# Limit on the number of indirect DMAs in flight in the GpSimd token scatter and gather

A Trainium2 kernel in raw Bass, reviewed for correctness before it was run.

## The reference

~~~python
import numpy as np
import jax
import jax.numpy as jnp
def _softmax(x, axis=-1):
    return jax.nn.softmax(x, axis=axis)
def _gelu(x):
    return jax.nn.gelu(x, approximate=True)
def _silu(x):
    return jax.nn.silu(x)
def _sigmoid(x):
    return jax.nn.sigmoid(x)
def _layernorm(x, axis=-1, eps=1e-05):
    m = jnp.mean(x, axis=axis, keepdims=True)
    v = jnp.var(x, axis=axis, keepdims=True)
    return (x - m) / jnp.sqrt(v + eps)
def _scatter_add(tgt, idx, src, axis=0):
    return tgt.at[idx].add(src)
def _segment_sum(src, seg, n):
    return jax.ops.segment_sum(src, seg, n)
kernel_name = 'mk_macaron_d1_jaxref_r8_ffa20f'
def setup_inputs(seed: int=0):
    np.random.seed(seed)
    _w = jnp.asarray
    def _L0_attn_setup():
        import jax, jax.numpy as jnp
        import numpy as np
        B, S, E, H = (2, 256, 128, 16)
        D = E // H
        key = jax.random.key(seed)
        ks = jax.random.split(key, 8)
        hidden_states = jax.random.normal(ks[0], (B, S, E), dtype=jnp.float32)
        Wq = jax.random.normal(ks[1], (E, E), dtype=jnp.float32) * 0.02
        Wk = jax.random.normal(ks[2], (E, E), dtype=jnp.float32) * 0.02
        Wv = jax.random.normal(ks[3], (E, E), dtype=jnp.float32) * 0.02
        bq = jnp.zeros((E,), jnp.float32)
        bk = jnp.zeros((E,), jnp.float32)
        bv = jnp.zeros((E,), jnp.float32)
        eye = jnp.eye(E, dtype=jnp.float32)
        Wfq = eye + jax.random.normal(ks[4], (E, E), dtype=jnp.float32) * 0.02
        Wfk = eye + jax.random.normal(ks[5], (E, E), dtype=jnp.float32) * 0.02
        bfq = jnp.zeros((E,), jnp.float32)
        bfk = jnp.zeros((E,), jnp.float32)
        return dict(hidden_states=hidden_states, Wq=Wq, bq=bq, Wk=Wk, bk=bk, Wv=Wv, bv=bv, Wfq=Wfq, bfq=bfq, Wfk=Wfk, bfk=bfk)
    _L0_attn_in = _L0_attn_setup()
    def _L0_ffn_setup():
        import jax, jax.numpy as jnp
        import numpy as np
        E = 32
        K = 4
        H = 128
        F = 128
        LIMIT = 7.0
        ALPHA = 1.702
        EPS = 1e-05
        def _rmsnorm(x, scale):
            t = x * jax.lax.rsqrt(jnp.mean(x * x, axis=-1, keepdims=True) + EPS)
            return t * scale
        def _swiglu(h):
            glu = jnp.minimum(h[..., ::2], LIMIT)
            lin = jnp.clip(h[..., 1::2], -LIMIT, LIMIT)
            return glu * jax.nn.sigmoid(ALPHA * glu) * (lin + 1.0)
        key = jax.random.key(seed)
        ks = jax.random.split(key, 8)
        B, S = (1, 128)
        x = jax.random.normal(ks[0], (B, S, H), dtype=jnp.float32)
        norm_scale = jnp.ones((H,), dtype=jnp.float32)
        gate_w = jax.random.normal(ks[1], (E, H), dtype=jnp.float32) * 0.02
        gate_b = jnp.zeros((E,), dtype=jnp.float32)
        w1 = jax.random.normal(ks[2], (E, 2 * F, H), dtype=jnp.float32) * 0.02
        b1 = jnp.zeros((E, 2 * F), dtype=jnp.float32)
        w2 = jax.random.normal(ks[3], (E, H, F), dtype=jnp.float32) * 0.02
        b2 = jnp.zeros((E, H), dtype=jnp.float32)
        return {'x': x, 'norm_scale': norm_scale, 'gate_w': gate_w, 'gate_b': gate_b, 'w1': w1, 'b1': b1, 'w2': w2, 'b2': b2}
    _L0_ffn_in = _L0_ffn_setup()
    _d = {'L0_attn_hidden_states': _L0_attn_in['hidden_states'], 'L0_attn_Wq': _L0_attn_in['Wq'], 'L0_attn_bq': _L0_attn_in['bq'], 'L0_attn_Wk': _L0_attn_in['Wk'], 'L0_attn_bk': _L0_attn_in['bk'], 'L0_attn_Wv': _L0_attn_in['Wv'], 'L0_attn_bv': _L0_attn_in['bv'], 'L0_attn_Wfq': _L0_attn_in['Wfq'], 'L0_attn_bfq': _L0_attn_in['bfq'], 'L0_attn_Wfk': _L0_attn_in['Wfk'], 'L0_attn_bfk': _L0_attn_in['bfk'], 'L0_ffn_norm_scale': _L0_ffn_in['norm_scale'], 'L0_ffn_gate_w': _L0_ffn_in['gate_w'], 'L0_ffn_gate_b': _L0_ffn_in['gate_b'], 'L0_ffn_w1': _L0_ffn_in['w1'], 'L0_ffn_b1': _L0_ffn_in['b1'], 'L0_ffn_w2': _L0_ffn_in['w2'], 'L0_ffn_b2': _L0_ffn_in['b2']}
    _x0 = _d['L0_attn_hidden_states']
    _d['L0_attn_hidden_states'] = jax.random.normal(jax.random.fold_in(jax.random.key(seed), 1), (16, 256, 128), dtype=_x0.dtype)
    del _x0
    return _d
def reference(L0_attn_hidden_states, L0_attn_Wq, L0_attn_bq, L0_attn_Wk, L0_attn_bk, L0_attn_Wv, L0_attn_bv, L0_attn_Wfq, L0_attn_bfq, L0_attn_Wfk, L0_attn_bfk, L0_ffn_norm_scale, L0_ffn_gate_w, L0_ffn_gate_b, L0_ffn_w1, L0_ffn_b1, L0_ffn_w2, L0_ffn_b2):
    def _L0_attn_ref(hidden_states, Wq, bq, Wk, bk, Wv, bv, Wfq, bfq, Wfk, bfk):
        import jax, jax.numpy as jnp
        import numpy as np
        B, S, E, H = (2, 256, 128, 16)
        D = E // H
        b, s, e = hidden_states.shape
        d = e // H
        q = jax.nn.softmax((hidden_states @ Wq.T + bq) @ Wfq.T + bfq, axis=-1)
        k = jax.nn.softmax((hidden_states @ Wk.T + bk) @ Wfk.T + bfk, axis=-1)
        v = hidden_states @ Wv.T + bv
        split = lambda t: t.reshape(b, s, H, d).transpose(0, 2, 1, 3)
        q, k, v = (split(q), split(k), split(v))
        scores = jnp.einsum('bhsd,bhtd->bhst', q, k)
        probs = scores / jnp.sum(scores, axis=-1, keepdims=True)
        ctx = jnp.einsum('bhst,bhtd->bhsd', probs, v)
        return ctx.transpose(0, 2, 1, 3).reshape(b, s, e)
    def _L0_ffn_ref(x, norm_scale, gate_w, gate_b, w1, b1, w2, b2):
        import jax, jax.numpy as jnp
        import numpy as np
        E = 32
        K = 4
        H = 128
        F = 128
        LIMIT = 7.0
        ALPHA = 1.702
        EPS = 1e-05
        def _rmsnorm(x, scale):
            t = x * jax.lax.rsqrt(jnp.mean(x * x, axis=-1, keepdims=True) + EPS)
            return t * scale
        def _swiglu(h):
            glu = jnp.minimum(h[..., ::2], LIMIT)
            lin = jnp.clip(h[..., 1::2], -LIMIT, LIMIT)
            return glu * jax.nn.sigmoid(ALPHA * glu) * (lin + 1.0)
        B, S, _ = x.shape
        t = _rmsnorm(x, norm_scale)
        g = t @ gate_w.T + gate_b
        tf = t.reshape(-1, H)
        gf = g.reshape(-1, E)
        T = tf.shape[0]
        vals, idx = jax.lax.top_k(gf, K)
        w = jax.nn.softmax(vals, axis=-1)
        combine = jnp.zeros((T, E), dtype=tf.dtype).at[jnp.arange(T)[:, None], idx].add(w)
        h1 = jnp.einsum('th,efh->tef', tf, w1) + b1
        h = _swiglu(h1)
        hw = h * combine[:, :, None]
        out = jnp.einsum('tef,ehf->th', hw, w2) + combine @ b2
        return x + out.reshape(B, S, H)
    x = L0_attn_hidden_states
    x = x + 0.5 * _L0_ffn_ref(_layernorm(x, axis=-1), L0_ffn_norm_scale, L0_ffn_gate_w, L0_ffn_gate_b, L0_ffn_w1, L0_ffn_b1, L0_ffn_w2, L0_ffn_b2)
    x = x + _L0_attn_ref(_layernorm(x, axis=-1), L0_attn_Wq, L0_attn_bq, L0_attn_Wk, L0_attn_bk, L0_attn_Wv, L0_attn_bv, L0_attn_Wfq, L0_attn_bfq, L0_attn_Wfk, L0_attn_bfk)
    x = x + 0.5 * _L0_ffn_ref(_layernorm(x, axis=-1), L0_ffn_norm_scale, L0_ffn_gate_w, L0_ffn_gate_b, L0_ffn_w1, L0_ffn_b1, L0_ffn_w2, L0_ffn_b2)
    return x
_drawn_inputs = setup_inputs
def setup_inputs(seed=0):
    import zlib
    import numpy as np
    out = dict(_drawn_inputs(seed))
    spreads = {'L0_attn_bq': (0.0, 0.1),
     'L0_attn_bk': (0.0, 0.1),
     'L0_attn_bv': (0.0, 0.1),
     'L0_attn_bfq': (0.0, 0.1),
     'L0_attn_bfk': (0.0, 0.1),
     'L0_ffn_norm_scale': (1.0, 0.2),
     'L0_ffn_gate_b': (0.0, 0.1),
     'L0_ffn_b1': (0.0, 0.1),
     'L0_ffn_b2': (0.0, 0.1)}
    factors = {}
    for name, (base, spread) in spreads.items():
        noise = np.random.default_rng([zlib.crc32(name.encode()), seed]).standard_normal(out[name].shape)
        drawn = base * np.exp(spread * noise) if base else spread * noise
        out[name] = jnp.asarray(drawn.astype(out[name].dtype))
    for name, factor in factors.items():
        out[name] = (out[name] * factor).astype(out[name].dtype)
    return out
~~~

## The kernel before

This version passed the check below.

Parts that the change does not touch are left out, as marked.

~~~python
from contextlib import ExitStack
import concourse.bass as bass
from concourse import mybir
P = 128
H = 128
NTOK = 4096
NTILE = NTOK // P
NCHUNK = 2
CT = NTILE // NCHUNK
NE = 32
TOPK = 4
PAIRS = CT * TOPK
GT = 4
EW = 3 * H
ST = -(-(CT * TOPK + NE - 1) // (2 * GT)) * 2 * GT
NG = ST // GT
GW = GT * H
SLOTS = ST * P
NB = CT // 2
NHEAD = 16
HD = H // NHEAD
EPS = 1e-5
LIMIT = 7.0
NPHASE = 2 * NCHUNK
NRG = CT // GT
CG = 4
NCG = CT // CG
KVW = H + NHEAD
NGF = NCHUNK * NG
COMB_A = NGF - CT
COMB_B = 2
CTB = CT * 5 // 8
STORE_LAG = 5
ALU = mybir.AluOpType
ACT = mybir.ActivationFunctionType
F32 = mybir.dt.float32
BF16 = mybir.dt.bfloat16
I32 = mybir.dt.int32
U32 = mybir.dt.uint32
X_AXIS = mybir.AxisListType.X
def sweep(eng, lead, n, tail, body, cut=None, late=None, steps=2):
    for k in range(lead):
        body(k, k % 2, k // 2)
    for first, stop, run in ((lead, cut or n, body), (cut or n, n, late)):
        if first < stop:
            assert (stop - first) % steps == 0 and first % 2 == 0
            with eng.Fori(0, (stop - first) // steps) as i:
                for j in range(steps):
                    run(i * steps + (first + j), j % 2, i * (steps // 2) + (first + j) // 2)
    for k in range(n, n + tail):
        (late or body)(k, k % 2, k // 2)
def live(k, lag, n):
    return not isinstance(k, int) or 0 <= k - lag < n
def wait_count(eng, sem, count):
    if not isinstance(count, int) or count > 0:
        eng.wait_ge(sem, count)
def build(nc, x, wq, bq, wk, bk, wvT, bv, wfqT, bfq, wfkT, bfk,
          nscale, gwT, gate_b, w12T, b1, b2, out, xs, ys):
    with ExitStack() as ctx:
        def sb(name, shape, dt=F32):
            return ctx.enter_context(nc.sbuf_tensor(name, shape, dt))
        def sem(name):
            return ctx.enter_context(nc.semaphore(name))
        X = sb("X", [P, NTILE * H])
        U = sb("U", [P, NTILE * H])
        W = sb("W", [P, NE * EW])
        YG = sb("YG", [P, PAIRS, H])
        xrow = sb("xrow", [P, 2, GW])
        xT = sb("xT", [P, 2, GW])
        glulin = sb("glulin", [P, 2, 2, GW])
        glu, lin = glulin[:, 0], glulin[:, 1]
        swish = sb("swish", [P, 2, GW])
        hid = sb("hid", [P, 2, GW])
        hidT = sb("hidT", [P, 2, GW])
        yrow = sb("yrow", [P, 2, GW])
        ident = sb("ident", [P, P])
        centre = sb("centre", [P, P])
        overH = sb("overH", [3, P], BF16)
        before = sb("before", [P, P], BF16)
        ones = sb("ones", [P, P], BF16)
        parts_on = sb("parts_on", [96, P], BF16)
        expert_no = sb("expert_no", [P, NE], BF16)
        slot_no = sb("slot_no", [NE, ST])
        steps128 = sb("steps128", [NE, CT])
        ends = sb("ends", [NE, NE], BF16)
        starts128 = sb("starts128", [NE, NE], BF16)
        headblock = sb("headblock", [P, H])
        headcol = sb("headcol", [P, NHEAD])
        scale_col = sb("scale_col", [P, 1])
        gw = sb("gw", [P, NE])
        gb_f = sb("gb_f", [96, NE])
        gb_r = sb("gb_r", [96, NE])
        gb_p = sb("gb_p", [96, NE], BF16)
        b1_f = sb("b1_f", [96, 2 * H])
        b1_r = sb("b1_r", [96, 2 * H])
        b1_p = sb("b1_p", [96, 2 * H], BF16)
        b1_3 = sb("b1_3", [3, NE * 2 * H], BF16)
        b2_s = sb("b2_s", [P, H])
        wq_s = sb("wq_s", [P, H])
        wk_s = sb("wk_s", [P, H])
        wfq_s = sb("wfq_s", [P, H])
        wfk_s = sb("wfk_s", [P, H])
        bqk_s = sb("bqk_s", [P, 2])
        qkvW = sb("qkvW", [P, 3 * H])
        abias_f = sb("abias_f", [96, 3 * H])
        abias_r = sb("abias_r", [96, 3 * H])
        abias_p = sb("abias_p", [96, 3 * H], BF16)
        st = sb("st", [P, NTILE * 6])
        sum2 = sb("sum2", [P, CT])
        dif = sb("dif", [P, CT])
        var = sb("var", [P, CT])
        vq = sb("vq", [P, 2 * CT])
        rs = sb("rs", [P, 2 * CT])
        nshift = sb("nshift", [P, CT])
        bscale = sb("bscale", [P, CT])
        bshift = sb("bshift", [P, CT])
        tT = xT
        top = sb("top", [P, CT * 8])
        topi = sb("topi", [P, CT * 8], U32)
        chosen = sb("chosen", [P, NCHUNK * PAIRS * NE], BF16)
        place = sb("place", [P, PAIRS * NE])
        mask = sb("mask", [P, CT * NE], BF16)
        counts = sb("counts", [NE, 1])
        over = sb("over", [NE, CT])
        ntiles = sb("ntiles", [NE, 1], BF16)
        span = sb("span", [NE, 1])
        ended = sb("ended", [NE, ST], BF16)
        eid = sb("eid", [1, NCHUNK * ST], I32)
        base = sb("base", [P, NE])
        where = sb("where", [P, CT * NE])
        pos = sb("pos", [P, PAIRS], I32)
        pos_a = sb("pos_a", [P, PAIRS], I32)
        pos_b = sb("pos_b", [P, PAIRS], I32)
        row = sb("row", [P, NCHUNK * PAIRS], I32)
        dlog = sb("dlog", [P, PAIRS])
        elog = sb("elog", [P, PAIRS])
        esum = sb("esum", [P, CT])
        erec = sb("erec", [P, CT])
        wtop = sb("wtop", [P, NCHUNK * PAIRS])
        arow = sb("arow", [P, 2, 2 * H])
        aT = hidT[:, 0].rearrange("p (s n) -> p s n", s=2)
        nmax = sb("nmax", [P, 2, 4])
        esm = swish[:].rearrange("p s (a h) -> p s a h", a=4)
        ssum = sb("ssum", [P, 2, 4])
        vext = sb("vext", [P, 2, 2, H + 2])
        qT = hidT[:, 1].rearrange("p (s n) -> p s n", s=2)
        kvd = sb("kvd", [P, 2, KVW])
        drec = sb("drec", [P, 2, NHEAD])
        ctxs = sb("ctxs", [P, 2, H])
        PS = ctx.enter_context(nc.psum_tensor("PS", [P, 8, 512], F32))
        TP = [PS[:, 0, :], PS[:, 1, :]]
        H1 = [PS[:, 2:4, :].rearrange("p a n -> p (a n)"), PS[:, 4:6, :].rearrange("p a n -> p (a n)")]
        HT = PS[:, 6, :]
        YP = PS[:, 7, :]
        LOG = [PS[:, 2, 0:GT * NE], PS[:, 5, 0:GT * NE]]
        RANK = PS[:, 3, :]
        CNT = PS[0:NE, 4, 0:1]
        SPAN = PS[0:NE, 4, 2:3]
        BASE = PS[:, 4, 4:4 + NE]
        EID = PS[0:1, 4, 64:64 + ST]
        KV = PS[:, 6, 0:H + 2]
        CTX = PS[:, 7, 0:2 * KVW].rearrange("p (a n) -> p a n", a=2)
        x_loaded = [sem(f"x_loaded{g}") for g in range(NRG)]
        x_rest_loaded = sem("x_rest_loaded")
        router_loaded = sem("router_loaded")
        b_loaded = sem("b_loaded")
        attn_loaded = sem("attn_loaded")
        w_loaded = sem("w_loaded")
        zero_ready = sem("zero_ready")
        filled = [sem(f"filled{c}") for c in range(NCHUNK)]
        const_step = sem("const_step")
        chain = sem("chain")
        stats_done = [sem(f"stats_done{c}") for c in range(NCHUNK)]
        var_ready = sem("var_ready")
        std_ready = sem("std_ready")
        norm_ready = sem("norm_ready")
        u_done = sem("u_done")
        u2_done = sem("u2_done")
        res_ready = sem("res_ready")
        base_done = sem("base_done")
        weighted = sem("weighted")
        b2_turned = sem("b2_turned")
        b2_copied = sem("b2_copied")
        b2_done = sem("b2_done")
        b2_added = sem("b2_added")
        uT_done = sem("uT_done")
        tT_done = sem("tT_done")
        logits_done = sem("logits_done")
        top_done = sem("top_done")
# ... lines 190 to 199 left out
        route_done = sem("route_done")
        scattered = [sem(f"scattered{c}") for c in range(NCHUNK)]
        xrow_loaded = [sem(f"xrow_loaded{r}") for r in range(2)]
        x_turned = sem("x_turned")
# ... lines 204 to 213 left out
        yrow_stored = [sem(f"yrow_stored{r}") for r in range(2)]
        gathered = [sem(f"gathered{r}") for r in range(2)]
        combined = sem("combined")
        fold_done = sem("fold_done")
        fold_copied = sem("fold_copied")
        bias_ready = sem("bias_ready")
        centre_ready = sem("centre_ready")
        shift_done = sem("shift_done")
        w_ready = sem("w_ready")
        b1_spread = sem("b1_spread")
        arow_ready = sem("arow_ready")
        a_turned = sem("a_turned")
        aT_ready = sem("aT_ready")
        qkv_done = sem("qkv_done")
        nmax_ready = sem("nmax_ready")
        esm_ready = sem("esm_ready")
        v_copied = sem("v_copied")
        q_turned = sem("q_turned")
        qT_ready = sem("qT_ready")
        kv_done = sem("kv_done")
        kvd_ready = sem("kvd_ready")
        ctx_done = sem("ctx_done")
        drec_ready = sem("drec_ready")
        ctxs_ready = sem("ctxs_ready")
        srec_ready = sem("srec_ready")
        attn_done = sem("attn_done")
        based = sem("based")
        out_stored = sem("out_stored")
        x_v = x.rearrange("(c t p) h -> c p t h", c=NCHUNK, p=P)
        out_v = out.rearrange("(g t p) h -> g p t h", t=CG, p=P)
        xs_v = [a.rearrange("(g p q) h -> g p (q h)", p=P, q=GT) for a in xs]
        ys_v = [a.rearrange("(g p q) h -> g p (q h)", p=P, q=GT) for a in ys]
        zero = YG[:, 0:PAIRS // 2, :].rearrange("p a h -> p (a h)")
        ZW = PAIRS // 2 * H
        NZ = SLOTS * H // (P * ZW)
        assert NZ * P * ZW == SLOTS * H
        NROUTER, NB12, NATTN, NW = 3, 3 + TOPK, 7 + 3, 1
        NCONST = 20
        def w1_pair(k):
            return W[:, bass.ds(k * (2 * EW), 2 * EW)].rearrange("p (e n) -> p e n", n=EW)[:, :, 0:2 * H]
        block = ctx.enter_context(nc.Block())
        @block.sync
        def _(sp):
            for g in range(NRG):
                t = slice(g * GT, (g + 1) * GT)
                sp.dma_start(X[:, g * GW:(g + 1) * GW].rearrange("p (t h) -> p t h", h=H), x_v[0][:, t])\
                    .then_inc(x_loaded[g], 16)
            sp.dma_start(scale_col[:], nscale).then_inc(router_loaded, 16)
            sp.dma_start(gw[:], gwT).then_inc(router_loaded, 16)
            sp.dma_start(gb_f[:], gate_b.partition_broadcast(96)).then_inc(router_loaded, 16)
            for r in range(3):
                sp.dma_start(b1_f[NE * r:NE * r + NE, :], b1).then_inc(b_loaded, 16)
            for k in range(TOPK):
                sp.dma_start(b2_s[NE * k:NE * k + NE, :], b2).then_inc(b_loaded, 16)
            sp.wait_ge(zero_ready, 1)
            for c in range(NCHUNK):
                for z in range(NZ):
                    sp.dma_start(xs[c].rearrange("(z p a) h -> z p (a h)", z=NZ, p=P)[z], zero)\
                        .then_inc(filled[c], 16)
                if c == 0:
                    for d in range(1, NCHUNK):
                        sp.dma_start(X[:, d * CT * H:(d + 1) * CT * H].rearrange("p (t h) -> p t h", h=H),
                                     x_v[d]).then_inc(x_rest_loaded, 16)
                    sp.dma_start(W[:], w12T).then_inc(w_loaded, 16)
                    for dst, src in ((wq_s, wq), (wk_s, wk), (wfq_s, wfqT), (wfk_s, wfkT)):
                        sp.dma_start(dst[:], src).then_inc(attn_loaded, 16)
                    sp.dma_start(qkvW[:, 2 * H:3 * H], wvT).then_inc(attn_loaded, 16)
                    sp.dma_start(bqk_s[:, 0:1], bq).then_inc(attn_loaded, 16)
                    sp.dma_start(bqk_s[:, 1:2], bk).then_inc(attn_loaded, 16)
                    for n, src in enumerate((bfq, bfk, bv)):
                        sp.dma_start(abias_f[:, n * H:(n + 1) * H], src.partition_broadcast(96)).then_inc(attn_loaded, 16)
            sp.wait_ge(bias_ready, 2)
            for q in range(3):
                sp.dma_start(b1_3[q:q + 1, :].rearrange("o (e n) -> o e n", n=2 * H), b1_p[NE * q:NE * q + NE, :])\
                    .then_inc(b1_spread, 16)
            def experts(f):
                def load(c, k, r):
                    wait_count(sp, x_turned, k + (f * NGF + c * NG - 1))
                    sp.dma_start(xrow[:, r, :], xs_v[c][bass.ds(k, 1)].rearrange("g p n -> (g p) n"))\
                        .then_inc(xrow_loaded[r], 16)
                def store(c, k, r):
                    sp.wait_ge(yrow_ready, k + (f * NGF + c * NG + 1))
                    sp.dma_start(ys_v[c][bass.ds(k, 1)].rearrange("g p n -> (g p) n"), yrow[:, r, :])\
                        .then_inc(yrow_stored[r], 16)
                lead = STORE_LAG + 1
                for c in range(NCHUNK):
                    sp.wait_ge(scattered[c], 16 * PAIRS * (f + 1))
                    for k in range(lead):
                        load(c, k, k % 2)
                        if k >= STORE_LAG:
                            store(c, k - STORE_LAG, (k - STORE_LAG) % 2)
                        elif c:
                            store(c - 1, NG + k - STORE_LAG, (k - STORE_LAG) % 2)
                    with sp.Fori(0, (NG - lead) // 2) as i:
                        for r in range(2):
                            load(c, i * 2 + (lead + r), r)
                            store(c, i * 2 + (lead + r - STORE_LAG), (r + STORE_LAG) % 2)
                for k in range(NG - STORE_LAG, NG):
                    store(NCHUNK - 1, k, k % 2)
            for f in range(2):
                experts(f)
            for c in range(NCHUNK):
                for g in range(NCG):
                    sp.wait_ge(b2_added, NCHUNK * NRG + c * NRG + (g + 1) * CG // GT)
                    sp.wait_ge(combined, PAIRS * (NCHUNK + c) + CG * TOPK * (g + 1))
                    t = c * CT + g * CG
                    sp.dma_start(out_v[c * NCG + g], X[:, t * H:(t + CG) * H].rearrange("p (t h) -> p t h", h=H))\
                        .then_inc(out_stored, 16)
            sp.wait_ge(out_stored, 16 * NCHUNK * NCG)
        @block.gpsimd
        def _(pool):
            made = [0]
            def step(ins):
                made[0] += 1
                ins.then_inc(const_step, 1)
            g = nc.gpsimd
            step(g.memset(ident[:], 0.0))
            step(g.memset(before[:], 1.0))
            step(g.memset(centre[:], -1.0 / H))
            step(g.memset(overH[:], 1.0 / H))
            step(g.memset(ends[:], 1.0))
            step(g.memset(starts128[:], 128.0))
            step(g.memset(headblock[:], 1.0))
            step(g.memset(headcol[:], 1.0))
            step(g.memset(ones[:], 1.0))
            step(g.iota(expert_no[:], [[1, NE]], base=0, channel_multiplier=0, allow_small_or_imprecise_dtypes=True))
            step(g.iota(slot_no[:], [[1, ST]], base=0, channel_multiplier=0, allow_small_or_imprecise_dtypes=True))
            step(g.iota(steps128[:], [[P, CT]], base=0, channel_multiplier=0, allow_small_or_imprecise_dtypes=True))
            pool.wait_ge(const_step, made[0])
            step(g.affine_select(out=ident[:], in_=ident[:], compare_op=ALU.not_equal, fill=1.0, base=0,
                                 pattern=[[-1, P]], channel_multiplier=1))
            step(g.affine_select(out=before[:], in_=before[:], compare_op=ALU.is_ge, fill=0.0, base=-1,
                                 pattern=[[1, P]], channel_multiplier=-1))
            step(g.affine_select(out=ends[:], in_=ends[:], compare_op=ALU.is_ge, fill=0.0,
                                 base=0, pattern=[[1, NE]], channel_multiplier=-1))
            step(g.affine_select(out=starts128[:], in_=starts128[:], compare_op=ALU.is_ge, fill=0.0,
                                 base=-1, pattern=[[1, NE]], channel_multiplier=-1))
            hb = headblock[:].rearrange("p (b d) -> p b d", d=HD)
            step(g.affine_select(out=hb, in_=hb, compare_op=ALU.is_ge, fill=0.0,
                                 base=0, pattern=[[-HD, NHEAD], [0, HD]], channel_multiplier=1))
            step(g.affine_select(out=headcol[:], in_=headcol[:], compare_op=ALU.is_ge, fill=0.0,
                                 base=0, pattern=[[-HD, NHEAD]], channel_multiplier=1))
            pool.wait_ge(const_step, made[0])
            step(g.affine_select(out=hb, in_=hb, compare_op=ALU.is_ge, fill=0.0,
                                 base=HD - 1, pattern=[[HD, NHEAD], [0, HD]], channel_multiplier=-1))
            step(g.affine_select(out=headcol[:], in_=headcol[:], compare_op=ALU.is_ge, fill=0.0,
                                 base=HD - 1, pattern=[[HD, NHEAD]], channel_multiplier=-1))
            assert made[0] == NCONST
            g.memset(YG[:, 0:PAIRS // 2, :], 0.0).then_inc(zero_ready, 1)
            def scatter(ph):
                c = ph % NCHUNK
                pool.wait_ge(u_done, CT // 2 * (ph + 1))
                pool.wait_ge(u2_done, CT // 2 * (ph + 1))
                pool.wait_ge(rows_ready, CT * ph + GT)
                if ph < NCHUNK:
                    pool.wait_ge(filled[c], 16 * NZ)
                for t in range(CT):
                    if t and t % GT == 0:
                        pool.wait_ge(rows_ready, CT * ph + t + GT)
                    for k in range(TOPK):
                        i = c * PAIRS + t * TOPK + k
                        pool.indirect_dma_start(
                            out=xs[c], out_offset=bass.IndirectOffsetOnAxis(ap=row[:, i:i + 1], axis=0),
                            in_=U[:, (c * CT + t) * H:(c * CT + t + 1) * H], in_offset=None,
                        ).then_inc(scattered[c], 16)
            def gather(ph):
                c = ph % NCHUNK
                for r in range(2):
                    pool.wait_ge(yrow_stored[r], 16 * (NG // 2) * (ph + 1))
                if ph == 0:
                    for d in range(NCHUNK):
                        pool.wait_ge(filled[d], 16 * NZ)
                for t in range(CT):
                    if ph and t % CG == 0:
                        pool.wait_ge(combined, PAIRS * (ph - 1) + TOPK * (t + CG))
                    wait_count(pool, gathered[t % 2], 16 * TOPK * ((ph * CT + t) // 2))
                    for k in range(TOPK):
                        i = c * PAIRS + t * TOPK + k
                        pool.indirect_dma_start(
                            out=YG[:, t * TOPK + k, :], out_offset=None,
                            in_=ys[c], in_offset=bass.IndirectOffsetOnAxis(ap=row[:, i:i + 1], axis=0),
                        ).then_inc(gathered[t % 2], 16)
            for f in range(2):
                for c in range(NCHUNK):
                    scatter(f * NCHUNK + c)
                for c in range(NCHUNK):
                    gather(f * NCHUNK + c)
        @block.scalar
        def _(act):
            a = nc.scalar
            def normalise(n):
                act.wait_ge(var_ready, n + 1)
                a.activation(vq[:], vq[:], ACT.Sqrt).then_inc(std_ready, 1)
            def route(ph, n):
                c = ph % NCHUNK
                normalise(n)
                act.wait_ge(norm_ready, n + 1)
                if ph >= NCHUNK:
                    act.wait_ge(scattered[c], 16 * PAIRS * (ph // NCHUNK))
                def rows(first, stop):
                    for t in range(first, stop):
                        i = (c * CT + t) * H
                        a.activation(U[:, i:i + H], X[:, i:i + H], ACT.Identity, scale=rs[:, CT + t:CT + t + 1],
                                     bias=nshift[:, t:t + 1]).then_inc(u_done, 1)
                rows(0, GT + 2)
                if ph == 0:
                    act.wait_ge(router_loaded, 16 * NROUTER)
                for q in range(NRG):
                    Q = ph * NRG + q
                    act.wait_ge(uT_done, Q + 1)
                    wait_count(act, logits_done, Q - 1)
                    a.activation(tT[:, q % 2, :], TP[q % 2], ACT.Copy, scale=scale_col[:, 0:1]).then_inc(tT_done, 1)
                    if q == 0:
                        rows(GT + 2, CT // 2)
                act.wait_ge(res_ready, ph + 1)
                for t in range(CT):
                    xt = X[:, (c * CT + t) * H:(c * CT + t + 1) * H]
                    if t < CT // 2:
                        act.wait_ge(u_done, CT // 2 * ph + t + 1)
                    else:
                        act.wait_ge(u2_done, CT // 2 * (ph - 1) + t + 1)
                    a.activation(xt, xt, ACT.Identity, scale=bscale[:, t:t + 1], bias=bshift[:, t:t + 1])\
                        .then_inc(base_done, 1)
                act.wait_ge(dlog_ready, ph + 1)
                a.activation(elog[:], dlog[:], ACT.Exp).then_inc(elog_ready, 1)
            def experts(f):
                g0 = f * NGF
                def step(k, r, m):
                    s = 1 - r
                    if live(k, 0, NGF):
                        act.wait_ge(x_turned, k + (g0 + 1))
                        wait_count(act, h1_done, k + (g0 - 1))
                        a.activation(xT[:, r, :], TP[r], ACT.Copy, bias=1.0).then_inc(xT_ready, 1)
                    if live(k, 4, NGF):
                        act.wait_ge(y_done, k + (g0 - 3))
                        wait_count(act, yrow_stored[r], (m + (g0 // 2 - 2)) * 16)
                        a.activation(yrow[:, r, :], YP, ACT.Copy).then_inc(yrow_ready, 1)
                    if live(k, 3, NGF):
                        act.wait_ge(hid_turned, k + (g0 - 2))
                        wait_count(act, y_done, k + (g0 - 4))
                        a.activation(hidT[:, s, :], HT, ACT.Copy).then_inc(hidT_ready, 1)
                    if live(k, 1, NGF):
                        act.wait_ge(glu_ready, k + g0)
                        wait_count(act, hid_ready, k + (g0 - 2))
                        a.activation(swish[:, s, :], glu[:, s, :], ACT.Gelu_apprx_sigmoid).then_inc(swish_ready, 1)
                sweep(act, 8, NGF, 4, step, steps=4)
            def attention(c, n):
                n0 = c * NB
                normalise(n)
                act.wait_ge(norm_ready, n + 1)
                def norm_rows(k, s):
                    wait_count(act, a_turned, k + (n0 - 1))
                    for i in range(2):
                        t = k * 2 + i
                        a.activation(arow[:, s, i * H:(i + 1) * H], X[:, bass.ds((t + c * CT) * H, H)], ACT.Identity,
                                     scale=rs[:, bass.ds(t, 1)], bias=nshift[:, bass.ds(t, 1)]).then_inc(arow_ready, 1)
                def step(k, r, m):
                    s = 1 - r
                    if live(k, -1, NB):
                        norm_rows(k + 1, s)
                    if live(k, 0, NB):
                        act.wait_ge(a_turned, k + (n0 + 1))
                        wait_count(act, qkv_done, k + (n0 - 1))
                        a.activation(aT[:, r, :], PS[:, 0, 0:2 * H], ACT.Copy).then_inc(aT_ready, 1)
                    if live(k, 2, NB):
                        act.wait_ge(q_turned, k + (n0 - 1))
                        wait_count(act, ctx_done, k + (n0 - 3))
                        a.activation(qT[:, r, :], PS[:, 1, 0:2 * H], ACT.Copy).then_inc(qT_ready, 1)
                    if live(k, 1, NB):
                        act.wait_ge(nmax_ready, k + n0)
                        wait_count(act, kv_done, k + (n0 - 2))
                        for i in range(4):
                            a.activation(esm[:, s, i, :], PS[:, 2 + 2 * s + i // 2, (i % 2) * H:(i % 2 + 1) * H], ACT.Exp,
                                         bias=nmax[:, s, i:i + 1], accum_out=ssum[:, s, i:i + 1]).then_inc(esm_ready, 1)
                    if c == 0 and live(k, 1, NB):
                        act.wait_ge(srec_ready, k + n0)
                        for i in range(2):
                            a.activation(vext[:, s, i, 0:H], PS[:, 2 + 2 * s + i, 2 * H:3 * H], ACT.Copy,
                                         scale=vext[:, s, i, H:H + 1]).then_inc(v_copied, 1)
                norm_rows(0, 0)
                sweep(act, 4, NB - 2, 5, step)
            for c in range(NCHUNK):
                route(c, c)
            def shifted_w1(k, r, m):
                act.wait_ge(shift_done, k + 1)
                a.activation(w1_pair(k), PS[:, 2 + r, :].rearrange("p (e n) -> p e n", e=2), ACT.Copy).then_inc(w_ready, 1)
            sweep(act, 0, NE // 2, 0, shifted_w1)
            def add_b2(f):
                for n in range(f * NCHUNK * NRG, (f + 1) * NCHUNK * NRG):
                    act.wait_ge(b2_turned, n + 1)
                    wait_count(act, b2_done, n - 1)
                    a.activation(xT[:, n % 2, :], TP[n % 2], ACT.Copy).then_inc(b2_copied, 1)
            add_b2(0)
            experts(0)
            for c in range(NCHUNK):
                attention(c, NCHUNK + 2 * c)
                route(NCHUNK + c, NCHUNK + 2 * c + 1)
            experts(1)
            add_b2(1)
        @block.vector
        def _(dve):
            v = nc.vector
            linked = [0]
            def link(ins):
                linked[0] += 1
                ins.then_inc(chain, 1)
                dve.wait_ge(chain, linked[0])
            def stats(t, c):
                v.bn_stats(st[:, bass.ds(t * 6, 6)], X[:, bass.ds(t * H, H)]).then_inc(stats_done[c], 1)
            def normalise(c, done, n, rows):
                dve.wait_ge(stats_done[c], CT * done)
                s6 = st[:, c * CT * 6:(c + 1) * CT * 6].rearrange("p (t s) -> p s t", s=6)
                linked[0] += 2
                v.tensor_tensor(sum2[:], s6[:, 1, :], s6[:, 4, :], ALU.add).then_inc(chain, 1)
                v.tensor_tensor(dif[:], s6[:, 1, :], s6[:, 4, :], ALU.subtract).then_inc(chain, 1)
                link(v.tensor_tensor(var[:], s6[:, 2, :], s6[:, 5, :], ALU.add))
                link(v.scalar_tensor_tensor(dif[:], dif[:], 0.25, dif[:], ALU.mult, ALU.mult))
                link(v.scalar_tensor_tensor(var[:], var[:], 1.0 / H, dif[:], ALU.mult, ALU.add))
                link(v.tensor_scalar(vq[:, 0:CT], var[:], EPS, None, ALU.add))
                v.scalar_tensor_tensor(vq[:, CT:2 * CT], vq[:, 0:CT], EPS, var[:], ALU.mult, ALU.add)\
                    .then_inc(var_ready, 1)
                dve.wait_ge(std_ready, n + 1)
                link(v.reciprocal(rs[:], vq[:]))
                v.scalar_tensor_tensor(nshift[:], sum2[:], -0.5, rs[:, rows], ALU.mult, ALU.mult)\
                    .then_inc(norm_ready, 1)
            def route(ph, n, between=None):
                c = ph % NCHUNK
                normalise(c, 1 if ph < NCHUNK else 3, n, slice(CT, 2 * CT))
                link(v.tensor_scalar(bscale[:], rs[:, 0:CT], 0.5, 1.0, ALU.mult, ALU.add))
                v.scalar_tensor_tensor(bshift[:], sum2[:], -0.25, rs[:, 0:CT], ALU.mult, ALU.mult).then_inc(res_ready, 1)
                dve.wait_ge(norm_ready, n + 1)
                if ph >= NCHUNK:
                    dve.wait_ge(scattered[c], 16 * PAIRS * (ph // NCHUNK))
                for t in range(CT // 2, CT):
                    i = (c * CT + t) * H
# ... lines 549 to 556 left out
                for q in range(NRG):
                    Q = ph * NRG + q
# ... lines 559 to 608 left out
                def slots_to_rows(first, stop):
# ... lines 610 to 613 left out
                    link(v.tensor_scalar(pos_b[:, pr], pos[:, pr], 9, 9, ALU.logical_shift_right, ALU.logical_shift_left))
                    v.tensor_tensor(row[:, c * PAIRS + first * TOPK:c * PAIRS + stop * TOPK], pos_a[:, pr], pos_b[:, pr],
                                    ALU.bitwise_or).then_inc(rows_ready, stop - first)
                def tile_experts():
# ... lines 618 to 636 left out
                def weights():
# ... lines 638 to 640 left out
                    link(v.reciprocal(erec[:], esum[:]))
                    link(v.scalar_tensor_tensor(wtop[:, c * PAIRS:(c + 1) * PAIRS].rearrange("p (t k) -> p t k", k=TOPK),
                                                el, 0.5, erec[:].rearrange("p (t o) -> p t o", o=1).broadcast_to(tk),
                                                ALU.mult, ALU.mult))
# ... lines 645 to 652 left out
            class Combine:
                def __init__(self, t, r, m, c, f):
                    self.t, self.r, self.m, self.c, self.f, self.ph = t, r, m, c, f, f * NCHUNK + c
                def add(self, j):
                    t, base = self.t, PAIRS * self.ph
                    if j == 0:
                        dve.wait_ge(gathered[self.r], (self.m + (self.ph * CT // 2 + 1)) * (16 * TOPK))
                    else:
                        dve.wait_ge(combined, t * TOPK + (base + j))
                    xt = X[:, bass.ds(t * H + self.c * CT * H, H)]
                    v.scalar_tensor_tensor(xt, YG[:, bass.ds(t * TOPK + j, 1), :].rearrange("p o h -> p (o h)"),
                                           wtop[:, bass.ds(t * TOPK + (self.c * PAIRS + j), 1)], xt,
                                           ALU.mult, ALU.add).then_inc(combined, 1)
                def stats(self):
                    dve.wait_ge(combined, self.t * TOPK + (PAIRS * self.ph + TOPK))
                    stats(self.t + self.c * CT, self.c)
            def experts(f, beside=()):
# ... lines 670 to 705 left out
            def combine(ph, first, stop):
                c = ph % NCHUNK
                dve.wait_ge(b2_added, (ph + 1) * NRG)
                for t0 in range(first, stop, 2):
                    for r in range(2):
                        dve.wait_ge(gathered[r], 16 * TOPK * ((ph * CT + t0) // 2 + 1))
                    for k in range(TOPK):
                        for t in (t0, t0 + 1):
                            if k:
                                dve.wait_ge(combined, PAIRS * ph + TOPK * t0 + 2 * (k - 1) + t % 2 + 1)
                            xt = X[:, (c * CT + t) * H:(c * CT + t + 1) * H]
                            w = c * PAIRS + t * TOPK + k
                            v.scalar_tensor_tensor(xt, YG[:, t * TOPK + k, :], wtop[:, w:w + 1], xt,
                                                   ALU.mult, ALU.add).then_inc(combined, 1)
                    if ph < NCHUNK:
                        for t in (t0, t0 + 1):
                            dve.wait_ge(combined, PAIRS * ph + TOPK * (t0 + 2) - 2 + t % 2 + 1)
                            stats(c * CT + t, c)
            def attention(c, n, beside=None):
# ... lines 725 to 1029 left out
def kernel(L0_attn_hidden_states, L0_attn_Wq, L0_attn_bq, L0_attn_Wk, L0_attn_bk, L0_attn_Wv, L0_attn_bv,
# ... lines 1031 to 1053 left out
    for name, a in laid:
        a = np.ascontiguousarray(a)
        arrays["in_" + name] = a
        args.append(nc.dram_tensor("in_" + name, a.shape, mybir.dt.from_np(a.dtype), kind="ExternalInput").ap())
    out = nc.dram_tensor("out", (NTOK, H), F32, kind="ExternalOutput").ap()
    xs = [nc.dram_tensor(f"xs{c}", (SLOTS, H), F32, kind="Internal").ap() for c in range(NCHUNK)]
    ys = [nc.dram_tensor(f"ys{c}", (SLOTS, H), F32, kind="Internal").ap() for c in range(NCHUNK)]
# ... lines 1061 to 1064 left out
~~~

## The change

The change bounds how many row scatters and row gathers the GpSimd queue keeps outstanding. A constant `FLY = 2` sets the window: before each indirect DMA the queue waits until the transfer two places earlier is counted on its completion semaphore. The existing semaphores `scattered[c]` and `gathered[t % 2]` are reused. The consumers' waits for whole batches stay as they were.

~~~diff
--- before.py
+++ after.py
@@ -30,8 +30,9 @@
 COMB_A = NGF - CT
 COMB_B = 2
 CTB = CT * 5 // 8
 STORE_LAG = 5
+FLY = 2
 ALU = mybir.AluOpType
 ACT = mybir.ActivationFunctionType
 F32 = mybir.dt.float32
 BF16 = mybir.dt.bfloat16
@@ -371,8 +372,11 @@
                     if t and t % GT == 0:
                         pool.wait_ge(rows_ready, CT * ph + t + GT)
                     for k in range(TOPK):
                         i = c * PAIRS + t * TOPK + k
+                        n = t * TOPK + k
+                        if n >= FLY:
+                            pool.wait_ge(scattered[c], 16 * (PAIRS * (ph // NCHUNK) + n + 1 - FLY))
                         pool.indirect_dma_start(
                             out=xs[c], out_offset=bass.IndirectOffsetOnAxis(ap=row[:, i:i + 1], axis=0),
                             in_=U[:, (c * CT + t) * H:(c * CT + t + 1) * H], in_offset=None,
                         ).then_inc(scattered[c], 16)
@@ -388,8 +392,12 @@
                         pool.wait_ge(combined, PAIRS * (ph - 1) + TOPK * (t + CG))
                     wait_count(pool, gathered[t % 2], 16 * TOPK * ((ph * CT + t) // 2))
                     for k in range(TOPK):
                         i = c * PAIRS + t * TOPK + k
+                        n = t * TOPK + k - FLY
+                        if n >= 0:
+                            pool.wait_ge(gathered[n // TOPK % 2],
+                                         16 * (TOPK * ((ph * CT + n // TOPK) // 2) + n % TOPK + 1))
                         pool.indirect_dma_start(
                             out=YG[:, t * TOPK + k, :], out_offset=None,
                             in_=ys[c], in_offset=bass.IndirectOffsetOnAxis(ap=row[:, i:i + 1], axis=0),
                         ).then_inc(gathered[t % 2], 16)
~~~

## The check

The check is the build for the chip, then a run in the instruction-level simulator with its race detector on. The run must end, and the outputs must be finite and agree with the reference within bounds. The ways it can end:

A. it passes
B. a data race: two accesses to the same memory (SBUF, PSUM or DRAM) that nothing orders, a PSUM bank conflict among them
C. a semaphore race: a wait that different increments can meet, or an increment or clear that is not ordered with a wait and can change what the wait sees
D. deadlock or hang: instructions wait on each other for ever, whether the build finds the cycle, the simulator stops, or the run times out
E. NaN or inf turns up in an output or on the way
F. wrong values: finite, but they differ from the reference by more than the check allows
G. a read of memory that was never written or still holds another tile's data, or an access out of bounds
H. the build refuses the kernel: no space, an operand or instruction that the hardware rules do not allow, or a check of the builder such as low-precision accumulation
I. the chip stops the program with an error

## The review, before the run

Only the Pool program changes. No tensor, index, shape, dtype or arithmetic differs, so the questions are semaphore counts, progress, and whether each new wait has one meaning.

**Counts, scatter.** `PAIRS` is 64. Each `scattered[c]` receives 64 × 16 per FFN pass, and `ph // NCHUNK` is the number of earlier passes on that chunk. Before transfer `n` the wait is 16 × (64f + n − 1). By then 64f + n transfers have been issued on that semaphore. The target is reachable and never exceeds what was issued.

**Counts, gather.** `CT` is 16, so each parity gets 8 tiles per phase, 32 × 16 per semaphore. For the transfer two places back, tile t' = n // 4, the target is 16 × (4 × (8·ph + t' // 2) + n % 4 + 1). This is the correct cumulative index on `gathered[t' % 2]`. At a phase start `n` is negative twice and no wait is added. The existing `wait_count` still covers slot parity, so the window is merely looser there.

**Progress.** Every new wait is on transfers Pool has already issued, and those need nothing further from Pool. No new cycle appears through `rows_ready`, `combined` or `yrow_stored`. A hang is unlikely.

**Data ordering.** Scatter reads of U are still guarded by `u_done`, `u2_done` and `rows_ready`. Reads of `xs` still follow `sp.wait_ge(scattered[c], 16 * PAIRS * (f + 1))`. Reuse of U still follows a full-pass wait on ScalarE and VectorE. Reuse of YG still follows `combined`, and its readers still wait for whole batches of 16 × TOPK. The new waits protect no data, so values, NaN and uninitialised reads are unaffected.

**What each new wait means.** This is the least trusted place. Take scatter with f = 0.
- Transfers 0 and 1 are issued with no wait and both increment `scattered[c]`.
- Before transfer 2, Pool waits for 16 × (0 + 2 + 1 − 2) = 16. The two in flight can supply 32.
- The 16 can come from transfer 0, from transfer 1, or from a mixture of their engines.
- Before transfer 3 the target is 32, with 0, 1 and 2 possibly still in flight, since the earlier wait did not prove 0 finished.

This repeats for every `n` from 2 to 63.

The gather has the same shape. At t = 0, k = 2 it waits for `gathered[0] >= 16` with transfers 0 and 1 both incrementing `gathered[0]`. At k = 3 it waits for 32 with three issued, and at t = 1, k = 0 for 48 with four. Only t = 1, k = 1 reaches the unambiguous 64. Splitting by tile parity does not separate the four transfers of one tile.

The Trainium skill's page "DMA: Bandwidth & Descriptors" says a DMA's 16 increments come from engines that finish independently. It also says issue order on one queue does not order completion, and that two in-flight DMAs sharing a semaphore can satisfy a wait meant for the first. Issuing both from Pool is therefore no defence.

**How the old code avoided this.** It never waits at an intermediate count with several unordered DMAs on the semaphore.
- `x_loaded` is one semaphore per group.
- `xrow_loaded[r]` and `yrow_stored[r]` hold one transfer each.
- `scattered[c]` is waited on only at the full 64 × 16 of a pass.
- `gathered[r]` is waited on only at a whole tile, and `wait_count(pool, gathered[t % 2], ...)` holds back the next batch of that parity.

The new waits are the first to break that discipline. A race detector should report the wait on `scattered[0]` in the first scatter phase, even though the result would probably be numerically right. A pass requires the checker to treat completions on the Pool queue as FIFO.

**Build.** `FLY` is a module constant, `n` is local, and wait targets are Python integers. There is no space or operand change.

Chances: A 0.10, B 0.02, C 0.83, D 0.02, E 0.005, F 0.01, G 0.005, H 0.01, I 0.00.

Forecast: C.

## The result

The version failed with a semaphore race.

~~~text
SemaphoreRace: Pool (I-443) waits for semaphore $143 scattered0 >= 16, which can be met by Pool (I-437) (incremented it to 16) and also by Pool (I-440) (incremented it to 32): on hardware the wait may pass after either.
~~~

## The repair

A later version passed the same check. Against the failing version:

~~~diff
--- before.py
+++ after.py
@@ -25,19 +25,18 @@
 NRG = CT // GT
 CG = 4
 NCG = CT // CG
 KVW = H + NHEAD
 NGF = NCHUNK * NG
 COMB_A = NGF - CT
 COMB_B = 2
 CTB = CT * 5 // 8
 STORE_LAG = 5
-FLY = 2
 ALU = mybir.AluOpType
 ACT = mybir.ActivationFunctionType
 F32 = mybir.dt.float32
 BF16 = mybir.dt.bfloat16
 I32 = mybir.dt.int32
 U32 = mybir.dt.uint32
 X_AXIS = mybir.AxisListType.X
 def sweep(eng, lead, n, tail, body, cut=None, late=None, steps=2):
     for k in range(lead):
@@ -142,18 +141,19 @@
         aT = hidT[:, 0].rearrange("p (s n) -> p s n", s=2)
         nmax = sb("nmax", [P, 2, 4])
         esm = swish[:].rearrange("p s (a h) -> p s a h", a=4)
         ssum = sb("ssum", [P, 2, 4])
         vext = sb("vext", [P, 2, 2, H + 2])
         qT = hidT[:, 1].rearrange("p (s n) -> p s n", s=2)
         kvd = sb("kvd", [P, 2, KVW])
         drec = sb("drec", [P, 2, NHEAD])
         ctxs = sb("ctxs", [P, 2, H])
+        spread = sb("spread", [P, 2 * H])
         PS = ctx.enter_context(nc.psum_tensor("PS", [P, 8, 512], F32))
         TP = [PS[:, 0, :], PS[:, 1, :]]
         H1 = [PS[:, 2:4, :].rearrange("p a n -> p (a n)"), PS[:, 4:6, :].rearrange("p a n -> p (a n)")]
         HT = PS[:, 6, :]
         YP = PS[:, 7, :]
         LOG = [PS[:, 2, 0:GT * NE], PS[:, 5, 0:GT * NE]]
         RANK = PS[:, 3, :]
         CNT = PS[0:NE, 4, 0:1]
         SPAN = PS[0:NE, 4, 2:3]
@@ -234,18 +234,19 @@
         kv_done = sem("kv_done")
         kvd_ready = sem("kvd_ready")
         ctx_done = sem("ctx_done")
         drec_ready = sem("drec_ready")
         ctxs_ready = sem("ctxs_ready")
         srec_ready = sem("srec_ready")
         attn_done = sem("attn_done")
         based = sem("based")
         out_stored = sem("out_stored")
+        rested = sem("rested")
         x_v = x.rearrange("(c t p) h -> c p t h", c=NCHUNK, p=P)
         out_v = out.rearrange("(g t p) h -> g p t h", t=CG, p=P)
         xs_v = [a.rearrange("(g p q) h -> g p (q h)", p=P, q=GT) for a in xs]
         ys_v = [a.rearrange("(g p q) h -> g p (q h)", p=P, q=GT) for a in ys]
         zero = YG[:, 0:PAIRS // 2, :].rearrange("p a h -> p (a h)")
         ZW = PAIRS // 2 * H
         NZ = SLOTS * H // (P * ZW)
         assert NZ * P * ZW == SLOTS * H
         NROUTER, NB12, NATTN, NW = 3, 3 + TOPK, 7 + 3, 1
@@ -355,58 +356,59 @@
             step(g.affine_select(out=headcol[:], in_=headcol[:], compare_op=ALU.is_ge, fill=0.0,
                                  base=0, pattern=[[-HD, NHEAD]], channel_multiplier=1))
             pool.wait_ge(const_step, made[0])
             step(g.affine_select(out=hb, in_=hb, compare_op=ALU.is_ge, fill=0.0,
                                  base=HD - 1, pattern=[[HD, NHEAD], [0, HD]], channel_multiplier=-1))
             step(g.affine_select(out=headcol[:], in_=headcol[:], compare_op=ALU.is_ge, fill=0.0,
                                  base=HD - 1, pattern=[[HD, NHEAD]], channel_multiplier=-1))
             assert made[0] == NCONST
             g.memset(YG[:, 0:PAIRS // 2, :], 0.0).then_inc(zero_ready, 1)
+            rests = [0]
+            def rest():
+                wait_count(pool, rested, rests[0])
+                rests[0] += 1
+                g.memset(spread[:], 0.0).then_inc(rested, 1)
             def scatter(ph):
                 c = ph % NCHUNK
                 pool.wait_ge(u_done, CT // 2 * (ph + 1))
                 pool.wait_ge(u2_done, CT // 2 * (ph + 1))
                 pool.wait_ge(rows_ready, CT * ph + GT)
                 if ph < NCHUNK:
                     pool.wait_ge(filled[c], 16 * NZ)
                 for t in range(CT):
                     if t and t % GT == 0:
                         pool.wait_ge(rows_ready, CT * ph + t + GT)
                     for k in range(TOPK):
                         i = c * PAIRS + t * TOPK + k
-                        n = t * TOPK + k
-                        if n >= FLY:
-                            pool.wait_ge(scattered[c], 16 * (PAIRS * (ph // NCHUNK) + n + 1 - FLY))
                         pool.indirect_dma_start(
                             out=xs[c], out_offset=bass.IndirectOffsetOnAxis(ap=row[:, i:i + 1], axis=0),
                             in_=U[:, (c * CT + t) * H:(c * CT + t + 1) * H], in_offset=None,
                         ).then_inc(scattered[c], 16)
+                        rest()
             def gather(ph):
                 c = ph % NCHUNK
                 for r in range(2):
                     pool.wait_ge(yrow_stored[r], 16 * (NG // 2) * (ph + 1))
                 if ph == 0:
                     for d in range(NCHUNK):
                         pool.wait_ge(filled[d], 16 * NZ)
                 for t in range(CT):
                     if ph and t % CG == 0:
                         pool.wait_ge(combined, PAIRS * (ph - 1) + TOPK * (t + CG))
                     wait_count(pool, gathered[t % 2], 16 * TOPK * ((ph * CT + t) // 2))
                     for k in range(TOPK):
                         i = c * PAIRS + t * TOPK + k
-                        n = t * TOPK + k - FLY
-                        if n >= 0:
-                            pool.wait_ge(gathered[n // TOPK % 2],
-                                         16 * (TOPK * ((ph * CT + n // TOPK) // 2) + n % TOPK + 1))
                         pool.indirect_dma_start(
                             out=YG[:, t * TOPK + k, :], out_offset=None,
                             in_=ys[c], in_offset=bass.IndirectOffsetOnAxis(ap=row[:, i:i + 1], axis=0),
                         ).then_inc(gathered[t % 2], 16)
+                        if ph < NPHASE - 1:
+                            rest()
             for f in range(2):
                 for c in range(NCHUNK):
                     scatter(f * NCHUNK + c)
                 for c in range(NCHUNK):
                     gather(f * NCHUNK + c)
         @block.scalar
         def _(act):
             a = nc.scalar
             def normalise(n):
~~~

## Which parts matter

Each of these was run through the same check:

- only the part of the repair at lines 151 to 151 (from `PS = ctx.enter_context(nc.psum_tensor("PS", [P, 8, 512], F32))`) of the failing version: failed with a semaphore race, as before
- only the part of the repair at lines 376 to 378 (from `n = t * TOPK + k`) of the failing version: failed with a semaphore race ("SemaphoreRace: Pool (I-841) waits for semaphore $160 gathered0 >= 16, which can be met by Pool (I-835) (incremented it to 16) and also by Pool (I-838) (incremented it to 32): on hardware the wait may pass after either.")
- the repair without its part at lines 34 to 34 (from `FLY = 2`) of the failing version: passed the check
- the repair without its part at lines 383 to 383 (from `def gather(ph):`) of the failing version: passed the check

## Why

**The fault.** Both new waits ask for an intermediate count on a semaphore that several unfinished DMAs increment. In the scatter the line is:

`pool.wait_ge(scattered[c], 16 * (PAIRS * (ph // NCHUNK) + n + 1 - FLY))`

In phase 0, `ph // NCHUNK` is 0 and `FLY` is 2, so the target is 16 × (n − 1). A target of 16 on `scattered[0]` therefore occurs only at `n = 2`. The message's wait `scattered0 >= 16` is the one placed before the third transfer.

The order of events is as follows.
1. Transfers 0 and 1 are issued with no window wait, because `n >= FLY` is false. Each carries `.then_inc(scattered[c], 16)`.
2. Pool then waits for 16, while the two transfers together supply 32.
3. Nothing orders the completion of transfer 0 before that of transfer 1. Either can meet the wait, so it does not prove that transfer 0 is done.

The tool says this: I-437 "incremented it to 16" and I-440 "incremented it to 32". Later trips have the same form, with n transfers issued and a wait for n − 1 of them.

**The gather has the same fault.** Its target is 16 × (TOPK × ((ph·CT + n // TOPK) // 2) + n % TOPK + 1). On `gathered[0]` this is 16 only for phase 0, `n = 0`, which is the wait before the third transfer of tile 0. Transfers 0 and 1 both increment `gathered[0]`. With only the scatter wait removed, the check failed on exactly that: `gathered0 >= 16`, met by I-835 and also by I-838. The tile parity in `gathered[t % 2]` cannot separate the four transfers of one tile.

**What removes it.** The two deletions do: the `n`/`if n >= FLY` block in `scatter` and the `n`/`if n >= 0` block in `gather`. Deleting the scatter block alone is not enough. Deleting both, together with the `FLY` constant, gives back the kernel before the change, which passed the same check. Deleting the gather block alone was not run.

This cures the race, since no wait at an ambiguous count remains in the changed code. It hides no unprotected data. SP waits for `16 * PAIRS * (f + 1)` on `scattered[c]`, and VectorE waits on `gathered` in whole tiles of `16 * TOPK`. Neither relied on the window.

**What has nothing to do with it.**
- Removing `FLY = 2`: the repair that keeps the constant passed.
- The `rest()` call in `scatter`: the repair without it passed.
- The `spread` tensor: adding it alone failed as before.
- `rested`, the `rest()` helper and its call in `gather` were not run apart from the rest of the repair. The kernel before the change lacks them and passed, so the check does not need them.

**What the repair gives up.** `rest()` waits for Pool's own earlier memset and then issues another. It spaces the DMAs but does not look at their completion, so nothing in the repair holds the number in flight to two. A window of two could be kept with one semaphore per slot: transfer n increments semaphore n % 2, and is issued only after that semaphore's full count so far has arrived. The consumers could then wait for the counts of both semaphores. This is not run.

**Not settled.** Each message printed names one race, so no run confirms the later trips one by one. Nothing shows whether the pacing helps speed.

## On a chip

The early pass is real on a chip: the Trainium skill's page "DMA: Bandwidth & Descriptors" says that two in-flight DMAs sharing a semaphore can satisfy a wait meant for the first, and reports stale data from it on trn2. In this kernel the shown code lets no data depend on the new waits, because consumers wait for full counts, so the expected harm is only that more than two transfers may be in flight. No chip run is shown.

## The review in hindsight

The review chose the right letter and named the wait that the tool reported. The deciding step was to put numbers into the first trip: "Before transfer 2, Pool waits for 16 × (0 + 2 + 1 − 2) = 16. The two in flight can supply 32." It then asked who else could supply those counts, and did not stop at the target being reachable.

It also worked out the gather separately, at t = 0, k = 2 on `gathered[0] >= 16`. The partial repair later failed at that very wait. Comparing the new waits with the kernel's existing full-count waits supported the forecast, and the observation that the new waits protect no data kept B and F low.

No real flaw shows in the steps that carried the forecast.

## What to carry to other kernels

When a change adds a wait on a DMA semaphore, count the increments of all transfers that can have been issued on it before the wait passes and are not yet proven complete. If they exceed what the target still needs, and the issuer did not wait for the counted ones before it issued the others, different transfers can meet the wait, and issuing them from one queue does not order their completion. Wait at the full count of everything that can have been issued by then, or give each in-flight slot its own semaphore, as the skill page advises, and wait for its full count before the slot is used again. Check every place that uses the pattern: here removing it from the scatter alone only moved the report to the gather.
